# A change to a kernel

A Trainium2 kernel in raw Bass. Each change is traced through the code before it is run; then its result is given, and at the end why.

## The inputs

From the reference program:

~~~python
kernel_name = 'mk_flamingo_gated_d1_seqx_r4_4456f3'
~~~

The reference program's inputs, by name, type and shape:

~~~text
x: float32 [32, 112, 512]
ctx_512: float32 [32, 375, 128]
g_xattn: float32 [1]
g_ffn: float32 [1]
L0_xattn_Wq: float32 [2048, 512]
L0_xattn_w_kc_q: float32 [16, 128, 384]
L0_xattn_w_kc_kv: float32 [16, 128, 128]
L0_xattn_W_qr: float32 [16, 384, 64]
L0_xattn_W_kr: float32 [16, 128, 64]
L0_xattn_Wo: float32 [512, 2048]
L0_ffn_w1: float32 [2048, 512]
L0_ffn_w2: float32 [512, 2048]
~~~

## The kernel

This version passes the check below. Parts that the changes do not touch are left out, as marked.

~~~python
from contextlib import ExitStack
import numpy as np
import concourse.bass as bass
from concourse import mybir
F32 = mybir.dt.float32
BF16 = mybir.dt.bfloat16
F32R = mybir.dt.float32r
ALU = mybir.AluOpType
ACT = mybir.ActivationFunctionType
AX = mybir.AxisListType
P = 128
B, S, DM = 32, 112, 512
L, LJ = 375, 3
LP = L // LJ
H, K, DC, DQ, R = 16, 128, 128, 384, 64
HID = 2048
GB = 4
NG = B // GB
GT = GB * S
CH = 4
CW = CH * S
CPB = H // CH
NC = GB * CPB
KT = DM // P
HT = HID // P
# ... lines 26 to 43 left out
def program(nc, t):
    with ExitStack() as ctx:
        def sb(name, shape, dt=F32):
            return ctx.enter_context(nc.sbuf_tensor(name, shape, dt))
        ident = sb("ident", [P, P])
        gate_x = sb("gate_x", [P, 1])
        gate_f = sb("gate_f", [P, 1])
        bank = ctx.enter_context(nc.psum_tensor("bank", [P, 8, BANK], F32))
# ... lines 52 to 70 left out
        with ExitStack() as inner:
# ... lines 72 to 81 left out
            with ExitStack() as s:
                ffn(nc, t, w, s, ident, stat, rstd, root, halves, bank)
def rstd_steps(nc, dve, act_root, done, stat, halves, rstd, root):
    v, y, r = root[:, 0, :], root[:, 1, :], root[:, 2, :]
    for b in range(B):
        last = nc.vector.bn_aggr(stat[:, b, :], halves[:, b, :])
    last.then_inc(done, 1)
    dve.wait_ge(done, 1)
    nc.vector.tensor_scalar(v, stat[:, :, 1], EPS, None, ALU.add).then_inc(done, 1)
    dve.wait_ge(act_root, 1)
    nc.vector.reciprocal(r, y).then_inc(done, 1)
    dve.wait_ge(done, 3)
    nc.vector.tensor_tensor(r, v, r, ALU.mult).then_inc(done, 1)
    dve.wait_ge(done, 4)
    nc.vector.tensor_tensor(r, r, y, ALU.add).then_inc(done, 1)
    dve.wait_ge(done, 5)
    nc.vector.tensor_scalar(r, r, 0.5, None, ALU.mult).then_inc(done, 1)
    dve.wait_ge(done, 6)
    nc.vector.reciprocal(rstd[:, :], r).then_inc(done, 1)
    dve.wait_ge(done, 7)
def prepare(nc, t, w, s, ident, gate_x, gate_f, bank):
    def sb(name, shape, dt=F32):
        return s.enter_context(nc.sbuf_tensor(name, shape, dt))
    def sem(name):
        return s.enter_context(nc.semaphore(name))
# ... lines 107 to 111 left out
    kv_in = sb("kv_in", [P, 2, DC])
# ... lines 113 to 120 left out
    fixed_in, head_in = sem("fixed_in"), [sem("head_in0"), sem("head_in1")]
    x_got = [sem(f"x_got{i}") for i in range(GB)]
    stored, xT_kept = sem("wvo_stored"), sem("xT_kept")
    x_stat, x_step, x_rooted, normed, x_turned, x_high, x_read = (
        sem("x_stat"), sem("x_step"), sem("x_rooted"), sem("x_normed"), sem("x_turned"), sem("x_high"), sem("x_read"))
    turned, small_out, folded, head_done = sem("turned"), sem("small_out"), sem("folded"), sem("head_done")
    wq_high, wvo_high, kc_high, kc_done = sem("wq_high"), sem("wvo_high"), sem("kc_high"), sem("kc_done")
    wq_out, a_out, made = sem("wq_out"), sem("a_out"), sem("made")
# ... lines 129 to 131 left out
    def _(sp):
        sp.dma_start(ident[:, :], t["identity"][:, :]).then_inc(fixed_in, 16)
        sp.dma_start(gate_x[:, :], t["g_xattn"].rearrange("(a b) -> a b", a=1).to_broadcast((P, 1))).then_inc(fixed_in, 16)
        sp.dma_start(gate_f[:, :], t["g_ffn"].rearrange("(a b) -> a b", a=1).to_broadcast((P, 1))).then_inc(fixed_in, 16)
        def one(ap, h):
            return ap[bass.ds(h, 1), :, :].rearrange("a q r -> (a q) r")
        def load(hh, p):
# ... lines 139 to 156 left out
        for p in range(2):
            load(0, p)
        with sp.Fori(0, H // 2 - 1) as hh:
            for p in range(2):
                store(hh * 2 + p)
                load(hh + 1, p)
# ... lines 163 to 169 left out
    def _(pool):
# ... lines 171 to 173 left out
        pool.sem_inc(kc_done, 2)
        for b in range(GB):
            load_x(0, b)
        def body(hh, more):
            for p in range(2):
                h = hh * 2 + p
                high, low = (w["Wkq"][:, part, bass.ds(h, 1), :, :].rearrange("p a j q -> p (a j) q") for part in range(2))
                pool.wait_ge(head_in[p], (hh + 1) * (16 * HEAD_DMAS))
                nc.gpsimd.tensor_copy(high, kc_in[:, p, :, :]).then_inc(kc_high, 1)
                pool.wait_ge(kc_high, h + 1)
                nc.gpsimd.tensor_tensor(low, kc_in[:, p, :, :], high.bitcast(F32), ALU.subtract).then_inc(kc_done, 1)
            if more:
# ... lines 186 to 191 left out
    def _(pe):
        pe.wait_ge(fixed_in, 48)
        pe.sem_inc(head_done, 2)
        pe.sem_inc(x_turned, GB)
        with pe.Fori(0, H // 2) as hh:
            for p in range(2):
# ... lines 198 to 200 left out
                for i in range(KT):
                    mm = nc.tensor.transpose(bank[:, 0, i * P:(i + 1) * P], wq_in[:, p, i * P:(i + 1) * P], ident[:, :])
                mm.then_inc(turned, 1)
                for i in range(KT):
                    nc.tensor.transpose(bank[:, 1, i * P:(i + 1) * P], wo_in[:, p, i, :], ident[:, :])
                for j in range(3):
                    nc.tensor.transpose(bank[0:R, 2, j * P:(j + 1) * P], qr_in[:, p, j, :], ident[:, :])
                nc.tensor.transpose(bank[0:R, 2, DQ:DQ + P], kr_in[:, p, :], ident[:, :]).then_inc(turned, 1)
                pe.wait_ge(small_out, h * 2 + 2)
                pe.wait_ge(a_out, h + 1)
                for j in range(3):
                    mm = nc.tensor.matmul(bank[:, 3, j * P:(j + 1) * P], rT[:, p, j * P:(j + 1) * P], rT[:, p, DQ:DQ + P], start=True, stop=True)
                mm.then_inc(folded, 1)
                pe.wait_ge(made, h + 1)
                nc.tensor.matmul(bank[:, 4, :], kv_in[:, p, :], woT[:, :], start=True, stop=True).then_inc(head_done, 1)
            for b in range(GB):
# ... lines 217 to 219 left out
                for i in range(KT):
                    mm = nc.tensor.transpose(bank[:, 5 + b % 2, i * S:(i + 1) * S], rows[:, b, i * P:(i + 1) * P], ident[0:S, 0:S])
                mm.then_inc(x_turned, 1)
    def wqT(part, h):
        return w["WqT"][:, part, bass.ds(h, 1), :, :].rearrange("p a t k -> p (a t k)")
    @block.scalar
    def _(act):
# ... lines 227 to 229 left out
        act.sem_inc(stored, 16)
        act.sem_inc(xT_kept, 16)
        with act.Fori(0, H // 2) as hh:
            for p in range(2):
                h = hh * 2 + p
                act.wait_ge(turned, h * 2 + 1)
                nc.scalar.copy(wqT(0, h), bank[:, 0, :]).then_inc(wq_high, 1)
                act.wait_ge(folded, h + 1)
                nc.scalar.copy(w["A"][:, bass.ds(h, 1), :, :].rearrange("p a t k -> p (a t k)"), bank[:, 3, 0:DQ]).then_inc(a_out, 1)
                act.wait_ge(head_done, h + 3)
                act.wait_ge(stored, h * 16 + 16)
                nc.scalar.copy(wvo[:, 0, :], bank[:, 4, :]).then_inc(wvo_high, 1)
# ... lines 242 to 245 left out
            for b in range(GB):
                act.wait_ge(x_turned, hh * GB + (b + 1 + GB))
                nc.scalar.copy(xT[:, 0, :, b, :], bank[:, 5 + b % 2, 0:GT].rearrange("p (t s) -> p t s", t=KT)).then_inc(x_high, 1)
    @block.vector
    def _(dve):
        dve.sem_inc(wq_out, 1)
        dve.sem_inc(a_out, 1)
        dve.sem_inc(made, 1)
        dve.sem_inc(x_read, 2)
        with dve.Fori(0, H // 2) as hh:
            for p in range(2):
# ... lines 257 to 262 left out
                nc.vector.tensor_tensor(wqT(1, h), bank[:, 0, :], wqT(0, h).bitcast(F32), ALU.subtract).then_inc(wq_out, 1)
                dve.wait_ge(wvo_high, h + 1)
                nc.vector.tensor_tensor(wvo[:, 1, :], bank[:, 4, :], wvo[:, 0, :].bitcast(F32), ALU.subtract).then_inc(made, 1)
                if p == 0:
                    v, y, r = small[:, 0, :], small[:, 1, :], small[:, 2, :]
                    for b in range(GB):
                        dve.wait_ge(x_got[b], (hh + 1) * 16)
                        last = nc.vector.bn_stats(halves[:, b, :], rows[:, b, :])
                    last.then_inc(x_stat, 1)
                    dve.wait_ge(x_stat, hh + 1)
                    nc.vector.memset(v, EPS).then_inc(x_step, 1)
                    for b in range(GB):
                        last = nc.vector.bn_aggr(stat[:, b, :], halves[:, b, :])
                    last.then_inc(x_step, 1)
                    dve.wait_ge(x_step, hh * 8 + 2)
                    nc.vector.tensor_tensor(v, stat[:, :, 1], v, ALU.add).then_inc(x_step, 1)
            dve.wait_ge(x_rooted, hh + 1)
            nc.vector.reciprocal(r, y).then_inc(x_step, 1)
            dve.wait_ge(x_step, hh * 8 + 4)
            nc.vector.tensor_tensor(r, v, r, ALU.mult).then_inc(x_step, 1)
            dve.wait_ge(x_step, hh * 8 + 5)
            nc.vector.tensor_tensor(r, r, y, ALU.add).then_inc(x_step, 1)
            dve.wait_ge(x_step, hh * 8 + 6)
            nc.vector.tensor_scalar(r, r, 0.5, None, ALU.mult).then_inc(x_step, 1)
            dve.wait_ge(x_step, hh * 8 + 7)
            nc.vector.reciprocal(small[:, 3, :], r).then_inc(x_step, 1)
            dve.wait_ge(x_step, hh * 8 + 8)
            for b in range(GB):
                nc.vector.tensor_scalar(rows[:, b, :], rows[:, b, :], stat[:, b, 0:1], small[:, 3, b:b + 1],
                                        ALU.subtract, ALU.mult).then_inc(normed, 1)
            for b in range(GB):
                dve.wait_ge(x_high, hh * GB + (b + 1))
                nc.vector.tensor_tensor(xT[:, 1, :, b, :], bank[:, 5 + b % 2, 0:GT].rearrange("p (t s) -> p t s", t=KT),
                                        xT[:, 0, :, b, :].bitcast(F32), ALU.subtract).then_inc(x_read, 1)
def project(nc, t, w, s, bank):
    def sb(name, shape, dt=F32):
        return s.enter_context(nc.sbuf_tensor(name, shape, dt))
    def sem(name):
        return s.enter_context(nc.semaphore(name))
# ... lines 302 to 307 left out
    table_in, xnT_got = sem("table_in"), sem("xnT_got")
    kept = [sem("absorbed_kept0"), sem("absorbed_kept1")]
    q_made, q_high_ready, qT_ready, big_made, swap_ready, part_done = (
        sem("q_made"), sem("q_high_ready"), sem("qT_ready"), sem("big_made"), sem("swap_ready"), sem("part_done"))
    summed, eff_made, eff_ready = sem("rope_summed"), sem("eff_made"), sem("eff_ready")
# ... lines 313 to 326 left out
    def _(pool):
# ... lines 328 to 330 left out
        def body(g, more):
            for h in range(H):
                if more and h == H - 2:
# ... lines 334 to 336 left out
                for m, j in enumerate(ORDER):
                    pool.wait_ge(part_done, (g * H + h) * 3 + (m + 1))
                    nc.gpsimd.tensor_tensor(r[:, 0, j, :], r[:, 0, j, :], r[:, 1, j, :], ALU.add).then_inc(summed, 1)
# ... lines 340 to 344 left out
    def _(pe):
# ... lines 346 to 349 left out
        def xn(part, i):
            return xnT[:, part, i, :, :].rearrange("p b s -> p (b s)")
        def project_head(g, h):
# ... lines 353 to 355 left out
            for i in range(KT):
                mm = three(bank[:, 6, 0:GT], w["WqT"][:, 0, h, i, :], w["WqT"][:, 1, h, i, :], xn(0, i), xn(1, i),
                           i == 0, i == KT - 1)
            mm.then_inc(q_made, 1)
        def enlarge(g, h):
# ... lines 361 to 363 left out
            for j in range(3):
                mm = three(bank[:, 3 * (h % 2) + j, 0:GT], w["Wkq"][:, 0, h, j, :], w["Wkq"][:, 1, h, j, :],
                           q_high[:, h % 2, :], q_low[:, :], True, True)
            mm.then_inc(big_made, 1)
        def absorb(g, h):
            pe.wait_ge(eff_ready, g * H + (h + 1))
            for m, j in enumerate(ORDER):
                pe.wait_ge(summed, (g * H + h) * 3 + (m + 1))
                mm = nc.tensor.matmul(bank[:, 7, 0:GT], w["A"][:, h, j, :], rope[:, h % 2, 0, j, :], start=(m == 0), stop=(m == 2))
            mm.then_inc(eff_made, 1)
# ... lines 374 to 382 left out
    def _(act):
        act.sem_inc(eff_ready, 1)
        act.sem_inc(kept[0], 16)
        act.sem_inc(kept[1], 16)
        with act.Fori(0, NG) as g:
            for h in range(H + 3):
                if h < H:
# ... lines 390 to 392 left out
                    nc.scalar.copy(q_high[:, h % 2, :], bank[:, 6, 0:GT]).then_inc(q_high_ready, 1)
                if h >= 3:
# ... lines 395 to 397 left out
                    nc.scalar.copy(absorbed[:, k % 2, :], bank[:, 7, 0:GT]).then_inc(eff_ready, 1)
                if 1 <= h <= H:
                    k = h - 1
                    act.wait_ge(big_made, g * H + h)
                    nc.scalar.copy(rope[0:64, k % 2, 1, 1, :], bank[64:128, 3 * (k % 2) + 1, 0:GT])
                    nc.scalar.copy(rope[64:128, k % 2, 1, 1, :], bank[0:64, 3 * (k % 2) + 1, 0:GT]).then_inc(swap_ready, 1)
    @block.vector
    def _(dve):
        dve.sem_inc(qT_ready, 1)
        dve.wait_ge(table_in, 32)
        def table(tab, a, b, n):
            return tab[:, a:b, :].rearrange("p j (a s) -> p j a s", a=1).to_broadcast((P, n, GB, S))
        def rotate(g, h):
            big, r = bank[:, 3 * (h % 2):3 * (h % 2) + 3, 0:GT].rearrange("p j (b s) -> p j b s", b=GB), rope[:, h % 2, :, :, :]
            dve.wait_ge(big_made, g * H + (h + 1))
            if h >= 2:
                dve.wait_ge(eff_made, g * H + (h - 1))
            def part(kind, j, src, tab):
                return nc.vector.tensor_tensor(r[:, kind, j:j + 1, :].rearrange("p j (b s) -> p j b s", b=GB),
                                               src, table(tab, j, j + 1, 1), ALU.mult)
            part(0, 0, big[:, 0:1, :, :], cos_q)
            part(1, 0, big[:, 2:3, :, :], sin_q).then_inc(part_done, 1)
            part(0, 2, big[:, 2:3, :, :], cos_q)
            part(1, 2, big[:, 0:1, :, :], sin_q).then_inc(part_done, 1)
            dve.wait_ge(swap_ready, g * H + (h + 1))
            part(0, 1, big[:, 1:2, :, :], cos_q)
            part(1, 1, r[:, 1, 1:2, :].rearrange("p j (b s) -> p j b s", b=GB), sin_q).then_inc(part_done, 1)
        with dve.Fori(0, NG) as g:
            for h in range(H + 3):
                if h < H:
                    dve.wait_ge(q_high_ready, g * H + (h + 1))
                    if h >= 1:
                        dve.wait_ge(big_made, g * H + h)
                    nc.vector.tensor_tensor(q_low[:, :], bank[:, 6, 0:GT], q_high[:, h % 2, :].bitcast(F32), ALU.subtract).then_inc(qT_ready, 1)
                if 1 <= h <= H:
                    rotate(g, h - 1)
def attend(nc, t, w, s, ident, gate_x, halves, bank):
    def sb(name, shape, dt=F32):
        return s.enter_context(nc.sbuf_tensor(name, shape, dt))
    def sem(name):
# ... lines 438 to 471 stand in the diff
    x1_kept = [sem(f"xk{b}") for b in range(GB)]
    block = s.enter_context(nc.Block())
    def score_tiles(i):
# ... lines 475 to 486 stand in the diff
        with eng.Fori(0, NG - 1) as g:
            body(g, True)
        body(NG - 1, False)
    @block.sync
    def _(sp):
        def load_q(g, c):
            sp.dma_start(QC[:, c * CH:(c + 1) * CH, :, :].rearrange("p h b s -> p h (b s)"),
                         t["absorbed"][bass.ds(g * H + c * CH, CH), :, :].rearrange("h p c -> p h c")).then_inc(q_got[c], 16)
        def body(g, more):
            for b in range(GB):
                sp.wait_ge(x1_ready, g * GB + (b + 1))
                sp.dma_start(x_res[:, b, :], t["x"][bass.ds(g * GB + b, 1), :, :].rearrange(
                    "a s d -> (a s) d")).then_inc(res_got[b], 16)
            if more:
                for c in range(CPB):
                    sp.wait_ge(part_low, g * H + (c + 1) * CH)
                    load_q(g + 1, c)
            for b in range(GB):
                sp.wait_ge(x1_ready, g * GB + (b + 5))
                sp.dma_start(t["x1"][bass.ds(g * GB + b, 1), :, :].rearrange("a s d -> (a s) d"),
                             x1[:, b, :]).then_inc(x1_kept[b], 16)
        for tab, name in ((cos_k, "cos_k"), (sin_k, "sin_k")):
            sp.dma_start(tab[:, :, :], t[name][:, :, :]).then_inc(fixed_in, 16)
        for c in range(CPB):
            load_q(0, c)
        groups(sp, body)
        for q in range(GB):
            sp.wait_ge(x1_kept[q], 16 * (NG + 1))
    @block.gpsimd
    def _(pool):
        def load_kv(n):
            pool.dma_start(kv_raw[:, :, :], t["ctx_512"][bass.ds(n, 1), :, :].rearrange(
                "a (p j) d -> (a p) j d", j=LJ)).then_inc(kv_got, 16)
        def sines(n):
            pool.wait_ge(kv_got, n * 16 + 16)
# ... lines 522 to 534 stand in the diff
        def q_rest(g, i):
            pool.wait_ge(q_high, g * NC + (i + 1))
            nc.gpsimd.tensor_tensor(q_parts[:, i % 2, 1, :, :], chunk(i), q_parts[:, i % 2, 0, :, :].bitcast(F32),
                                    ALU.subtract).then_inc(q_ready, 1)
        def body(g, more):
# ... lines 540 to 575 stand in the diff
            pe.wait_ge(q_ready, g * NC + (i + 1))
# ... lines 577 to 583 stand in the diff
                c_high, c_low = (flat(q_parts[:, i % 2, part, :, :]) for part in range(2))
                nc.tensor.matmul(out, k_high, c_high, start=True, stop=False, skip_group_check=True)
                nc.tensor.matmul(out, k_high, c_low, start=False, stop=False, skip_group_check=True)
                mm = nc.tensor.matmul(out, k_low, c_high, start=False, stop=False, skip_group_check=True)
            mm.then_inc(scored, 1)
        def turn_max(g, i, more):
# ... lines 590 to 599 stand in the diff
        def add_shift(g, i):
            pe.wait_ge(shift_ready, g * NC + (i + 1))
            for j in range(LJ):
# ... lines 603 to 645 stand in the diff
                for m in range(KT):
                    high, low = (w["Wvo"][:, h, part, m * P:(m + 1) * P] for part in range(2))
                    c_high, c_low = (ctx_parts[:, h % 2, part, :] for part in range(2))
                    nc.tensor.matmul(bank[:, m, 0:GT], high, c_high, start=(h == 0), stop=False)
                    nc.tensor.matmul(bank[:, m, 0:GT], high, c_low, start=False, stop=False)
                    mm = nc.tensor.matmul(bank[:, m, 0:GT], low, c_high, start=False, stop=(h == H - 1))
                mm.then_inc(part_used, 1)
            mm = None
            pe.wait_ge(outT_ready, g * 2 + 2)
            for b in range(GB):
# ... lines 656 to 719 stand in the diff
        def low(g, h):
            dve.wait_ge(part_high, g * H + (h + 1))
            nc.vector.tensor_tensor(ctx_parts[:, h % 2, 1, :], QC[:, h, :, :].rearrange("p b s -> p (b s)"),
                                    ctx_parts[:, h % 2, 0, :].bitcast(F32), ALU.subtract).then_inc(part_low, 1)
        def kvT_rest(g, b):
# ... lines 725 to 765 stand in the diff
            nc.vector.tensor_copy(outT[:, 2:4, :], bank[:, 2:4, 0:GT]).then_inc(outT_ready, 1)
            for b in range(GB):
                n = g * GB + b
                dve.wait_ge(out_turned, n + 1)
                dve.wait_ge(res_got[b], g * 16 + 16)
                dve.wait_ge(x1_kept[b], g * 16 + 16)
                nc.vector.scalar_tensor_tensor(x1[:, b, :], bank[0:S, 4 + b, :], gate_x[0:S, :], x_res[:, b, :],
# ... lines 773 to 779 stand in the diff
    def sb(name, shape, dt=F32):
        return s.enter_context(nc.sbuf_tensor(name, shape, dt))
    def sem(name):
        return s.enter_context(nc.semaphore(name))
    IN = 4
    ident_b = sb("ident_b", [P, P], BF16)
    ones_f = sb("ones_f", [P, P])
    w_in = sb("w_in", [P, IN, HID])
    magnitude = sb("magnitude", [P, HID])
    low = sb("low", [P, 2, HID], BF16)
    tern = sb("tern", [P, 2, HID], BF16)
    total = sb("total", [P, IN, 1])
    scale = sb("scale", [P, IN, 3])
    diag = sb("diag", [P, 2, P])
    w_got = [sem(f"wg{i}") for i in range(IN)]
    summed, scale_step, low_ready, tern_ready, w_turned, w_out, row_made, row_out, ident_set = (
        sem("summed"), sem("scale_step"), sem("low_ready"), sem("tern_ready"), sem("w_turned"), sem("w_out"),
        sem("row_made"), sem("row_out"), sem("ident_set"))
    NT = KT + HT
    block = s.enter_context(nc.Block())
    def tile_of(n):
        return (HID if n < KT else DM), n % 2
    @block.sync
    def _(sp):
        for n in range(NT):
            width = tile_of(n)[0]
# ... lines 806 to 810 left out
    def _(pool):
        for n in range(NT):
# ... lines 813 to 816 left out
            nc.gpsimd.tensor_scalar(low[:, q, 0:width], w_in[:, n % IN, 0:width], scale[:, n % IN, 2:3], None,
                                    ALU.is_lt).then_inc(low_ready, 1)
    @block.vector
    def _(dve):
        nc.vector.memset(ones_f[:, :], 1.0)
        nc.vector.tensor_copy(ident_b[:, :], ident[:, :]).then_inc(ident_set, 1)
        for n in range(NT + 2):
            if n < NT:
                sc = scale[:, n % IN, :]
                dve.wait_ge(summed, n + 1)
                nc.vector.tensor_scalar(sc[:, 0:1], total[:, n % IN, :], 1.0 / tile_of(n)[0], 1e-5, ALU.mult, ALU.max).then_inc(scale_step, 1)
                dve.wait_ge(scale_step, 3 * n + 1)
                nc.vector.tensor_scalar(sc[:, 1:2], sc[:, 0:1], 0.5, None, ALU.mult).then_inc(scale_step, 1)
                nc.vector.tensor_scalar(sc[:, 2:3], sc[:, 0:1], -0.5, None, ALU.mult).then_inc(scale_step, 1)
            if 1 <= n <= NT:
# ... lines 832 to 835 left out
                nc.vector.tensor_scalar(diag[:, q, :], ident[:, :], scale[:, k % IN, 0:1], None, ALU.mult)
                dve.wait_ge(low_ready, k + 1)
                nc.vector.scalar_tensor_tensor(tern[:, q, 0:width], w_in[:, k % IN, 0:width], scale[:, k % IN, 1:2],
                                               low[:, q, 0:width], ALU.is_gt, ALU.subtract).then_inc(tern_ready, 1)
            if n >= 2:
# ... lines 841 to 843 left out
                if k < KT:
                    nc.vector.tensor_scalar(w["w2s"][:, k * P:(k + 1) * P], bank[:, 6 + q, 0:P], gate_f[:, :], None, ALU.mult).then_inc(row_out, 1)
# ... lines 846 to 848 left out
    def _(pe):
        pe.wait_ge(ident_set, 1)
        for n in range(NT):
# ... lines 852 to 860 left out
            nc.tensor.matmul(bank[:, 6 + q, 0:P], ones_f[:, :], diag[:, q, :], start=True, stop=True).then_inc(row_made, 1)
    @block.scalar
    def _(act):
        seen = 0
        for step in range(NT + 2):
# ... lines 866 to 878 left out
            if n < KT:
                for half in range(2):
                    last = nc.scalar.copy(w["w2T"][:, half * 8:half * 8 + 8, n * P:(n + 1) * P],
                                          bank[:, 3 * q + half, :].bitcast(BF16).rearrange("p (i c) -> p i c", c=P))
            else:
                m = n - KT
                last = nc.scalar.copy(w["w1T"][:, :, m * P:(m + 1) * P],
                                      bank[:, 3 * q, 0:BANK // 2].bitcast(BF16).rearrange("p (i c) -> p i c", c=P))
            last.then_inc(w_out, 1)
def ffn(nc, t, w, s, ident, stat, rstd, root, halves, bank):
    def sb(name, shape, dt=F32):
        return s.enter_context(nc.sbuf_tensor(name, shape, dt))
    def sem(name):
        return s.enter_context(nc.semaphore(name))
    RING = 4
# ... lines 894 to 903 left out
    shift = sb("ln_shift", [S, B])
    z = sb("z", [S, 2, DM])
    low = sb("minus_magic", [P, 1])
    x_got = [sem(f"f_xg{i}") for i in range(RING)]
    kept = [sem(f"f_k{i}") for i in range(RING)]
    root_done, root_step, shift_ready = sem("f_root_done"), sem("f_root_step"), sem("f_shift")
    y_ready, y_step, y_quant, y_turned, yT_ready = (
        sem("y_ready"), sem("y_step"), sem("y_quant"), sem("y_turned"), sem("yT_ready"))
    hid_made, hid_ready, gelu_done, h_maxed, h_step, h_quant, h_turned, hT_even, hT_odd = (
        sem("hid_made"), sem("hid_ready"), sem("gelu_done"), sem("h_maxed"), sem("h_step"), sem("h_quant"),
        sem("h_turned"), sem("hT_even"), sem("hT_odd"))
    z_made, z_ready, out_ready = sem("z_made"), sem("z_ready"), sem("out_ready")
# ... lines 916 to 932 left out
    def chunk(q):
        return slice(q * BANK, (q + 1) * BANK)
# ... lines 935 to 951 left out
    def _(pool):
        pool.sem_inc(out_ready, 4)
        for q in range(RING):
            pool.sem_inc(kept[q], 16)
        def step(i, o):
            n, r = tile(i, o - 1), (o - 1) % RING
            if n is not None:
                pool.wait_ge(z_ready, n + 2)
                pool.wait_ge(kept[r], turn(i, o - 1) * 16)
                nc.gpsimd.tensor_tensor(out[:, r, :], z[:, (o - 1) % 2, :], x1[:, r, :], ALU.add).then_inc(out_ready, 1)
        pipeline(pool, step)
    @block.vector
    def _(dve):
        nc.vector.memset(low[:, :], -MAGIC).then_inc(shift_ready, 1)
        dve.sem_inc(yT_ready, 1)
        dve.sem_inc(hid_ready, 4)
        dve.sem_inc(hT_even, 1)
        dve.sem_inc(z_ready, 1)
        rstd_steps(nc, dve, root_done, root_step, stat, halves, rstd, root)
        nc.vector.scalar_tensor_tensor(shift[:, :], stat[:, :, 0], -1.0, rstd[:, :], ALU.mult, ALU.mult).then_inc(shift_ready, 1)
        def made(b, bo, q):
            dve.wait_ge(hid_made, b * NQ + (q + 1))
            nc.vector.scalar_tensor_tensor(hid[:, bo % 2, chunk(q)], bank[0:S, q, :], top[:, bo % RING, 1:2],
                                           w["w1s"][0:S, chunk(q)], ALU.mult, ALU.mult).then_inc(hid_ready, 1)
        def maxed(b, bo, q):
            dve.wait_ge(gelu_done, b * NQ + (q + 1))
            nc.vector.tensor_reduce(h_top[:, bo % RING, q:q + 1], hid[:, bo % 2, chunk(q)], AX.X, ALU.max,
                                    apply_absolute_value=True).then_inc(h_maxed, 1)
        def turned(c, co, q):
            dve.wait_ge(h_turned, c * NQ + (q + 1))
            nc.vector.tensor_scalar(hT[:, co % 2, 4 * q:4 * q + 4, :], bank[:, 4, 0:GT].rearrange("p (i s) -> p i s", i=4),
                                    MAGIC, None, ALU.subtract).then_inc(hT_even, 1)
        def step(i, o):
# ... lines 985 to 995 left out
            if a is not None:
                m = top[:, ao % RING, :]
                dve.wait_ge(y_ready, a + 1)
                nc.vector.tensor_reduce(m[:, 0:1], y[:, ao % 2, :], AX.X, ALU.max, apply_absolute_value=True).then_inc(y_step, 1)
                dve.wait_ge(y_step, a * 3 + 1)
                nc.vector.tensor_scalar(m[:, 1:2], m[:, 0:1], 1e-5, 1.0 / 127.0, ALU.max, ALU.mult).then_inc(y_step, 1)
                dve.wait_ge(y_step, a * 3 + 2)
                nc.vector.reciprocal(m[:, 2:3], m[:, 1:2]).then_inc(y_step, 1)
            if b is not None:
# ... lines 1005 to 1009 left out
                nc.vector.tensor_reduce(m[:, 4:5], m[:, 0:4], AX.X, ALU.max).then_inc(h_step, 1)
                dve.wait_ge(h_step, b * 3 + 1)
                nc.vector.tensor_scalar(m[:, 5:6], m[:, 4:5], 1e-5, 1.0 / 127.0, ALU.max, ALU.mult).then_inc(h_step, 1)
                dve.wait_ge(h_step, b * 3 + 2)
                nc.vector.reciprocal(m[:, 6:7], m[:, 5:6]).then_inc(h_step, 1)
            if c is not None:
                turned(c, co, 2)
            if a is not None:
                dve.wait_ge(y_turned, a + 1)
                nc.vector.tensor_scalar(yT[:, ao % 2, :, :], bank[:, 6, 0:GT].rearrange("p (i s) -> p i s", i=KT),
                                        MAGIC, None, ALU.subtract).then_inc(yT_ready, 1)
            if d is not None:
                dve.wait_ge(z_made, d + 1)
                dve.wait_ge(out_ready, d + 3)
                nc.vector.scalar_tensor_tensor(z[:, do % 2, :], bank[0:S, 7, :], h_top[:, do % RING, 5:6], w["w2s"][0:S, :],
                                               ALU.mult, ALU.mult).then_inc(z_ready, 1)
        pipeline(dve, step)
    @block.scalar
    def _(act):
        act.sem_inc(hT_odd, 1)
        act.wait_ge(root_step, 2)
        nc.scalar.activation(root[:, 1, :], root[:, 0, :], ACT.Sqrt).then_inc(root_done, 1)
        act.wait_ge(shift_ready, 2)
        def quant(c, co, q):
            if q == 0:
                act.wait_ge(h_step, c * 3 + 3)
            part = hid[:, co % 2, chunk(q)]
            nc.scalar.activation(part, part, ACT.Copy, bias=MAGIC, scale=h_top[:, co % RING, 6:7]).then_inc(h_quant, 1)
        def gelu(b, bo, q):
            act.wait_ge(hid_ready, b * NQ + (q + 5))
            part = hid[:, bo % 2, chunk(q)]
            nc.scalar.activation(part, part, ACT.Gelu_apprx_tanh).then_inc(gelu_done, 1)
        def turned(c, co, q):
            act.wait_ge(h_turned, c * NQ + (q + 1))
            nc.scalar.activation(hT[:, co % 2, 4 * q:4 * q + 4, :], bank[:, 5, 0:GT].rearrange("p (i s) -> p i s", i=4),
                                 ACT.Identity, bias=low[:, :]).then_inc(hT_odd, 1)
        def step(i, o):
# ... lines 1047 to 1050 left out
            for q in range(NQ):
# ... lines 1052 to 1055 left out
                if q == 1 and a is not None:
                    act.wait_ge(x_got[ao % RING], turn(i, ao) * 16)
                    nc.scalar.activation(y[:, ao % 2, :], x1[:, ao % RING, :], ACT.Identity, bias=shift[:, bass.ds(a, 1)],
                                         scale=rstd[:, bass.ds(a, 1)]).then_inc(y_ready, 1)
                if q == 2 and c is not None:
                    turned(c, co, 1)
            if a is not None:
                act.wait_ge(y_step, a * 3 + 3)
                nc.scalar.activation(y_q[:, ao % 2, :], y[:, ao % 2, :], ACT.Copy, bias=MAGIC,
                                     scale=top[:, ao % RING, 2:3]).then_inc(y_quant, 1)
# ... lines 1066 to 1069 left out
    def _(pe):
        def first(i, o, b, q):
# ... lines 1072 to 1074 left out
            for k in range(KT):
                mm = nc.tensor.matmul(bank[0:S, q, :], yT[:, o % 2, k, :], w["w1T"][:, k, chunk(q)],
                                      start=(k == 0), stop=(k == KT - 1))
            mm.then_inc(hid_made, 1)
        def turn_hid(i, o, c, q):
            pe.wait_ge(h_quant, c * NQ + (q + 1))
            pe.wait_ge(hT_odd if q % 2 else hT_even, c * 2 + (q // 2 + 1))
            for k in range(4):
                mm = nc.tensor.transpose(bank[:, 4 + q % 2, k * S:(k + 1) * S],
                                         hid[:, o % 2, (4 * q + k) * P:(4 * q + k + 1) * P], ident[0:S, 0:S])
            mm.then_inc(h_turned, 1)
        def second(i, o, d, q):
# ... lines 1087 to 1090 left out
            for k in range(4 * q, 4 * q + 4):
                mm = nc.tensor.matmul(bank[0:S, 7, :], hT[:, o % 2, k, :], w["w2T"][:, k, :], start=(k == 0), stop=(k == HT - 1))
            if q == NQ - 1:
                mm.then_inc(z_made, 1)
        def step(i, o):
# ... lines 1096 to 1110 left out
            if a is not None:
                pe.wait_ge(y_quant, a + 1)
                pe.wait_ge(yT_ready, a + 1)
                for k in range(KT):
                    mm = nc.tensor.transpose(bank[:, 6, k * S:(k + 1) * S], y_q[:, o % 2, k * P:(k + 1) * P], ident[0:S, 0:S])
                mm.then_inc(y_turned, 1)
# ... lines 1117 to 1138 left out
~~~

## The check

Each version is built for the chip and then run in the instruction-level simulator with its race detector on. The run must end, and the outputs must be finite and agree with the reference within bounds. A version can fail by a data race, a semaphore race, a deadlock, NaN or inf, wrong values, a read of memory that it has not written, or a refusal by the build. The simulator fills memory that was never written with NaN and refuses most reads of bytes that still belong to an earlier tile.

## Change 1, to the kernel above

~~~diff
--- before.py
+++ after.py
@@ -438,34 +438,31 @@
         return s.enter_context(nc.semaphore(name))
     cos_k, sin_k = sb("cos_k_sb", [LP, LJ, DC]), sb("sin_k_sb", [LP, LJ, DC])
     ones_b = sb("ones_b", [P, P], BF16)
-    ones_f = sb("a_ones_f", [P, P])
-    ones_r = sb("ones_r", [LP, P], F32R)
     QC = sb("QC", [P, H, GB, S])
     ctx_parts = sb("ctx_parts", [P, 2, 2, GT], F32R)
     outT = sb("outT", [P, KT, GT])
     q_parts = sb("q_parts", [P, 2, 2, CH, S], F32R)
     kv_raw = sb("kv_raw", [LP, LJ, DC])
     kv_tmp = sb("kv_tmp", [LP, LJ, DC])
-    kv_rot = sb("kv_rot", [LP, LJ, DC])
-    kv_parts = sb("kv_parts", [LP, 2, 2, LJ, DC], F32R)
+    kv_sb = sb("kv_sb", [LP, 2, LJ, DC + 1])
     kvT_parts = sb("kvT_parts", [P, 2, 2, LJ, LP], F32R)
     top3 = sb("top3", [LP, 2, CH, S])
     neg_max = sb("neg_max", [S, 2, CH])
     shift = sb("shift", [S, 2, CH, S], BF16)
-    probs = sb("probs", [LP, LJ, CW])
-    p_parts = sb("p_parts", [LP, 2, 2, LJ, CW], F32R)
-    r_sum = sb("r_sum", [P, 2, CW])
+    probs = sb("probs", [LP, 2, LJ, CW])
+    ctx_n = sb("ctx_n", [S, 2, CH // 2, DC])
+    r_sum = sb("r_sum", [S, 2, CH // 2])
     x_res = sb("x_res", [S, GB, DM])
     x1 = sb("x1_rows", [S, GB, DM])
     fixed_in, wvo_got, ones_set = sem("fixed_in2"), sem("wvo_got"), sem("ones_set")
     q_got = [sem(f"q_got{c}") for c in range(CPB)]
     q_high, q_ready = sem("q_part_high"), sem("q_part_ready")
-    kv_got, kv_step, kv_ready, kv_high, kv_low = sem("kv_got"), sem("kv_step"), sem("kv_ready"), sem("kv_high"), sem("kv_low")
+    kv_got, kv_step, kv_ready = sem("kv_got"), sem("kv_step"), sem("kv_ready")
     kv_turned, kvT_high, kvT_ready = sem("kv_turned"), sem("kvT_high"), sem("kvT_ready")
     scored, top3_ready, top3_turned, max_ready, shift_ready, shifted = (
         sem("scored"), sem("top3_ready"), sem("top3_turned"), sem("max_ready"), sem("shift_ready"), sem("shifted"))
-    exp_done, p_high, p_low, sums_made, sum_read, ctx_made, ctx_ready = (
-        sem("exp_done"), sem("p_high"), sem("p_low"), sem("sums_made"), sem("sum_read"), sem("ctx_made"), sem("ctx_ready"))
+    probs_ready, ctx_made, sum_read, ctx_ready, ctx_turned, ctxT_ready = (
+        sem("probs_ready"), sem("ctx_made"), sem("sum_read"), sem("ctx_ready"), sem("ctx_turned"), sem("ctxT_ready"))
     part_high, part_low, part_used = sem("part_high"), sem("part_low"), sem("part_used")
     out_made, outT_ready, out_turned, x1_ready = sem("out_made"), sem("outT_ready"), sem("out_turned"), sem("x1_ready")
     res_got = [sem(f"rg{b}") for b in range(GB)]
@@ -475,12 +472,17 @@
         return bank[0:LP, 3 * (i % 2):3 * (i % 2) + LJ, 0:CW]
     top3_T = bank[0:S, 7, 0:CH * P].rearrange("p (u l) -> p u l", u=CH)[:, :, 0:LP]
     kvT_out = bank[:, 7, 0:L].rearrange("p (j l) -> p j l", j=LJ)
+    ctx_out = bank[0:S, 6, 0:(CH // 2) * (DC + 1)].rearrange("p (u c) -> p u c", c=DC + 1)
+    CREDIT = 2 * CPB
     TURN = CPB - 2
     def next_batch(i, more, step):
         return i < NC and i % CPB == step and (i < NC - CPB or more)
     def chunk(i):
         b, h = i // CPB, CH * (i % CPB)
         return QC[:, h:h + CH, b, :]
+    def halves_of(i, e):
+        b, h = i // CPB, CH * (i % CPB) + e * (CH // 2)
+        return QC[:, h:h + CH // 2, b, :]
     def flat(ap):
         return ap.rearrange("p u s -> p (u s)")
     def groups(eng, body):
@@ -522,13 +524,13 @@
             half = DC // 2
             nc.gpsimd.tensor_tensor(kv_tmp[:, :, 0:half], kv_raw[:, :, half:DC], sin_k[:, :, 0:half], ALU.mult)
             nc.gpsimd.tensor_tensor(kv_tmp[:, :, half:DC], kv_raw[:, :, 0:half], sin_k[:, :, half:DC], ALU.mult).then_inc(kv_step, 1)
-        def cosines(n, load):
+        def cosines(n, q, load, wait=True):
             pool.wait_ge(kv_step, n * 2 + 1)
             nc.gpsimd.tensor_tensor(kv_raw[:, :, :], kv_raw[:, :, :], cos_k[:, :, :], ALU.mult).then_inc(kv_step, 1)
             pool.wait_ge(kv_step, n * 2 + 2)
-            pool.wait_ge(kv_turned, n + 1)
-            pool.wait_ge(kv_low, n + 1)
-            nc.gpsimd.tensor_tensor(kv_rot[:, :, :], kv_raw[:, :, :], kv_tmp[:, :, :], ALU.add).then_inc(kv_ready, 1)
+            if wait:
+                pool.wait_ge(ctx_made, n * CREDIT)
+            nc.gpsimd.tensor_tensor(kv_sb[:, q, :, 0:DC], kv_raw[:, :, :], kv_tmp[:, :, :], ALU.add).then_inc(kv_ready, 1)
             if load:
                 pool.wait_ge(kv_ready, n + 1)
                 load_kv(n + 1)
@@ -540,36 +542,28 @@
             for i in range(NC + 1):
                 if i + 1 < NC:
                     q_rest(g, i + 1)
-                if i >= 1:
-                    k = i - 1
-                    for j in range(LJ):
-                        pool.wait_ge(p_high, (g * NC + k) * LJ + (j + 1))
-                        nc.gpsimd.tensor_tensor(p_parts[:, k % 2, 1, j, :], probs[:, j, :],
-                                                p_parts[:, k % 2, 0, j, :].bitcast(F32), ALU.subtract).then_inc(p_low, 1)
                 if next_batch(i, more, 0):
                     sines(g * GB + (i // CPB + 1))
                 if next_batch(i, more, 1):
-                    cosines(g * GB + (i // CPB + 1), more or i // CPB < GB - 2)
+                    cosines(g * GB + (i // CPB + 1), (i // CPB + 1) % 2, more or i // CPB < GB - 2)
             if more:
                 q_rest(g + 1, 0)
         load_kv(0)
         for h in range(0, H, 4):
             pool.dma_start(w["Wvo"][:, h:h + 4, :, :], t["wvo"][h:h + 4].rearrange("h p k d -> p h k d")).then_inc(wvo_got, 16)
         pool.wait_ge(fixed_in, 32)
-        pool.sem_inc(kv_turned, 1)
-        pool.sem_inc(kv_low, 1)
-        pool.sem_inc(p_low, LJ)
+        nc.gpsimd.memset(kv_sb[:, :, :, DC:DC + 1], 1.0).then_inc(ones_set, 1)
         sines(0)
-        cosines(0, True)
+        cosines(0, 0, True, wait=False)
         q_rest(0, 0)
         groups(pool, body)
     @block.tensor
     def _(pe):
-        pe.sem_inc(ctx_made, 2)
+        pe.sem_inc(ctx_made, CREDIT)
         def turn_kv(g, b):
             pe.wait_ge(kv_ready, g * GB + (b + 1))
             for j in range(LJ):
-                mm = nc.tensor.transpose(kvT_out[:, j, :], kv_rot[:, j, :], ident[0:LP, 0:LP])
+                mm = nc.tensor.transpose(kvT_out[:, j, :], kv_sb[:, b % 2, j, 0:DC], ident[0:LP, 0:LP])
             mm.then_inc(kv_turned, 1)
         def score(g, i):
             b, c = i // CPB, i % CPB
@@ -577,7 +571,7 @@
             if c == 0:
                 pe.wait_ge(kvT_ready, g * GB + (b + 1))
             if i >= 2:
-                pe.wait_ge(exp_done, (g * NC + (i - 1)) * LJ)
+                pe.wait_ge(probs_ready, g * NC + (i - 1))
             for j in range(LJ):
                 out = score_tiles(i)[:, j, :]
                 k_high, k_low = (kvT_parts[:, b % 2, part, j, :] for part in range(2))
@@ -590,10 +584,8 @@
             if i == 0:
                 pe.wait_ge(x1_ready, g * GB + GB)
             pe.wait_ge(top3_ready, g * NC + (i + 1))
-            if i >= 2:
-                pe.wait_ge(sum_read, g * NC + (i - 1))
-            if next_batch(i, more, TURN):
-                pe.wait_ge(kvT_ready, g * GB + (i // CPB + 2))
+            if i >= 3:
+                pe.wait_ge(ctxT_ready, g * (2 * NC) + (2 * i - 4))
             for u in range(CH):
                 mm = nc.tensor.transpose(top3_T[:, u, :], top3[:, i % 2, u, :], ident[0:LP, 0:LP])
             mm.then_inc(top3_turned, 1)
@@ -603,43 +595,45 @@
                 mm = nc.tensor.matmul(score_tiles(i)[:, j, :], ones_b[0:S, 0:LP], flat(shift[:, i % 2, :, :]),
                                       start=False, stop=True, skip_group_check=True)
             mm.then_inc(shifted, 1)
-        def sums(g, i):
-            pe.wait_ge(p_low, (g * NC + (i + 1)) * LJ + LJ)
-            if i >= 1:
-                pe.wait_ge(sum_read, g * NC + i)
-            pe.wait_ge(max_ready, g * NC + min(i + 2, NC))
-            for part in range(2):
+        def context(g, i, e):
+            pe.wait_ge(probs_ready, g * NC + (i + 1))
+            if 2 * i + e:
+                pe.wait_ge(ctx_ready, g * (2 * NC) + (2 * i + e))
+            for u in range(CH // 2):
+                a = (e * (CH // 2) + u) * S
                 for j in range(LJ):
-                    mm = nc.tensor.matmul(bank[:, 7, 0:CW], ones_r[:, :], p_parts[:, i % 2, part, j, :],
-                                          start=(part == 0 and j == 0), stop=(part == 1 and j == LJ - 1))
-            mm.then_inc(sums_made, 1)
-        def context(g, i):
-            b = i // CPB
-            if i % CPB == 0:
-                pe.wait_ge(kv_low, g * GB + (b + 2))
-            if i >= 1:
-                pe.wait_ge(ctx_ready, g * NC + i)
-            for j in range(LJ):
-                k_high, k_low = (kv_parts[:, b % 2, part, j, :] for part in range(2))
-                p_hi, p_lo = (p_parts[:, i % 2, part, j, :] for part in range(2))
-                nc.tensor.matmul(bank[:, 6, 0:CW], k_high, p_hi, start=(j == 0), stop=False)
-                nc.tensor.matmul(bank[:, 6, 0:CW], k_high, p_lo, start=False, stop=False)
-                mm = nc.tensor.matmul(bank[:, 6, 0:CW], k_low, p_hi, start=False, stop=(j == LJ - 1))
+                    mm = nc.tensor.matmul(ctx_out[:, u, :], probs[:, i % 2, j, a:a + S], kv_sb[:, (i // CPB) % 2, j, :],
+                                          start=(j == 0), stop=(j == LJ - 1), skip_group_check=True)
             mm.then_inc(ctx_made, 1)
+        def turn_context(g, i, e):
+            n = 2 * i + e
+            pe.wait_ge(ctx_ready, g * (2 * NC) + (n + 1))
+            if n:
+                pe.wait_ge(ctxT_ready, g * (2 * NC) + n)
+            for u in range(CH // 2):
+                mm = nc.tensor.transpose(bank[:, 7, u * S:(u + 1) * S], ctx_n[:, e, u, :], ident[0:S, 0:S])
+            mm.then_inc(ctx_turned, 1)
         def body(g, more):
-            for i in range(NC + 2):
+            for i in range(NC + 3):
                 if i < NC:
                     score(g, i)
+                if i >= 3:
+                    pe.wait_ge(max_ready, g * NC + min(i, NC))
+                    turn_context(g, i - 3, 1)
                 if 1 <= i <= NC:
                     add_shift(g, i - 1)
-                if i >= 2:
-                    sums(g, i - 2)
-                    context(g, i - 2)
-                if next_batch(i, more, TURN):
-                    pe.wait_ge(sum_read, g * NC + (i - 1))
-                    turn_kv(g, i // CPB + 1)
+                if 2 <= i < NC + 2:
+                    context(g, i - 2, 0)
                 if i < NC:
                     turn_max(g, i, more)
+                if 2 <= i < NC + 2:
+                    context(g, i - 2, 1)
+                pe.wait_ge(max_ready, g * NC + min(i + 1, NC))
+                if next_batch(i, more, TURN):
+                    turn_kv(g, i // CPB + 1)
+                    pe.wait_ge(kvT_ready, g * GB + (i // CPB + 2))
+                if 2 <= i < NC + 2:
+                    turn_context(g, i - 2, 0)
             pe.wait_ge(wvo_got, 16 * (H // 4))
             for h in range(H):
                 pe.wait_ge(part_low, g * H + (h + 1))
@@ -656,64 +650,68 @@
                 for m in range(KT):
                     mm = nc.tensor.transpose(bank[0:S, 4 + b, m * P:(m + 1) * P], outT[:, m, b * S:(b + 1) * S], ident[:, :])
                 mm.then_inc(out_turned, 1)
-        pe.wait_ge(ones_set, 3)
+        pe.wait_ge(ones_set, 1)
         turn_kv(0, 0)
         groups(pe, body)
     @block.scalar
     def _(act):
         def kvT_lead(g, b):
-            act.wait_ge(kv_turned, g * GB + (b + 2))
+            act.wait_ge(kv_turned, g * GB + (b + 1))
             nc.scalar.copy(kvT_parts[:, b % 2, 0, :, :], kvT_out).then_inc(kvT_high, 1)
-        def kv_lead(g, b):
-            act.wait_ge(kv_ready, g * GB + (b + 1))
-            if b:
-                act.wait_ge(ctx_made, g * NC + (CPB * (b - 1) + 2))
-            nc.scalar.copy(kv_parts[:, b % 2, 0, :, :], kv_rot[:, :, :]).then_inc(kv_high, 1)
         def q_lead(g, i):
             if i < CPB:
                 act.wait_ge(q_got[i], g * 16 + 16)
             if i >= 2:
                 act.wait_ge(scored, g * NC + (i - 1))
             nc.scalar.copy(q_parts[:, i % 2, 0, :, :], chunk(i)).then_inc(q_high, 1)
+        def norm_context(g, i, e):
+            n = 2 * i + e
+            act.wait_ge(sum_read, g * (2 * NC) + (n + 1))
+            if n >= 2:
+                act.wait_ge(ctx_turned, g * (2 * NC) + (n - 1))
+            for u in range(CH // 2):
+                last = nc.scalar.activation(ctx_n[:, e, u, :], ctx_out[:, u, 0:DC], ACT.Copy, scale=r_sum[:, e, u:u + 1])
+            last.then_inc(ctx_ready, 1)
+        def copy_context(g, i, e):
+            act.wait_ge(ctx_turned, g * (2 * NC) + (2 * i + e + 1))
+            nc.scalar.copy(halves_of(i, e), bank[:, 7, 0:(CH // 2) * S].rearrange("p (h s) -> p h s", h=CH // 2)).then_inc(ctxT_ready, 1)
         def high(g, h):
-            act.wait_ge(ctx_ready, g * NC + (NC - CPB + h // CH + 1))
+            act.wait_ge(ctxT_ready, g * (2 * NC) + (2 * (NC - CPB) + h // (CH // 2) + 1))
             if h >= 2:
                 act.wait_ge(part_used, g * H + (h - 1))
             nc.scalar.copy(ctx_parts[:, h % 2, 0, :], QC[:, h, :, :].rearrange("p b s -> p (b s)")).then_inc(part_high, 1)
         def body(g, more):
-            for i in range(NC + 2):
+            for i in range(NC + 3):
                 if i + 1 < NC:
                     q_lead(g, i + 1)
+                if i >= 3:
+                    copy_context(g, i - 3, 1)
                 if 1 <= i <= NC:
                     k = i - 1
                     act.wait_ge(shifted, g * NC + (k + 1))
-                    act.wait_ge(ctx_made, g * NC + (k + 1))
-                    for j in range(LJ):
-                        act.wait_ge(p_low, (g * NC + k) * LJ + (j + 1))
-                        nc.scalar.activation(probs[:, j, :], score_tiles(k)[:, j, :], ACT.Exp).then_inc(exp_done, 1)
-                        act.wait_ge(exp_done, (g * NC + k) * LJ + (j + 1))
-                        nc.scalar.copy(p_parts[:, k % 2, 0, j, :], probs[:, j, :]).then_inc(p_high, 1)
+                    act.wait_ge(ctx_made, (g * NC + k) * 2 + (CREDIT - 2))
+                    nc.scalar.activation(probs[:, k % 2, :, :], score_tiles(k), ACT.Exp).then_inc(probs_ready, 1)
+                if 2 <= i < NC + 2:
+                    norm_context(g, i - 2, 0)
+                    norm_context(g, i - 2, 1)
                 if next_batch(i, more, TURN):
-                    kv_lead(g, i // CPB + 1)
                     kvT_lead(g, i // CPB + 1)
-                if i >= NC:
-                    high(g, i - NC)
+                if 2 <= i < NC + 2:
+                    copy_context(g, i - 2, 0)
+                if i > NC:
+                    high(g, i - NC - 1)
             for h in range(2, H):
                 high(g, h)
             if more:
                 q_lead(g + 1, 0)
             act.wait_ge(part_used, g * H + H)
             nc.scalar.copy(outT[:, 0:2, :], bank[:, 0:2, 0:GT]).then_inc(outT_ready, 1)
-        kv_lead(0, 0)
         kvT_lead(0, 0)
         q_lead(0, 0)
         groups(act, body)
     @block.vector
     def _(dve):
-        nc.vector.memset(ones_b[:, :], 1.0).then_inc(ones_set, 1)
-        nc.vector.memset(ones_f[:, :], 1.0).then_inc(ones_set, 1)
-        dve.wait_ge(ones_set, 2)
-        nc.vector.tensor_copy(ones_r[:, :], ones_f[0:LP, :]).then_inc(ones_set, 1)
+        nc.vector.memset(ones_b[:, :], 1.0)
         dve.sem_inc(x1_ready, 4)
         for b in range(GB):
             dve.sem_inc(x1_kept[b], 16)
@@ -725,41 +723,33 @@
             dve.wait_ge(kvT_high, g * GB + (b + 1))
             nc.vector.tensor_tensor(kvT_parts[:, b % 2, 1, :, :], kvT_out, kvT_parts[:, b % 2, 0, :, :].bitcast(F32),
                                     ALU.subtract).then_inc(kvT_ready, 1)
-        def kv_rest(g, b):
-            dve.wait_ge(kv_high, g * GB + (b + 1))
-            nc.vector.tensor_tensor(kv_parts[:, b % 2, 1, :, :], kv_rot[:, :, :], kv_parts[:, b % 2, 0, :, :].bitcast(F32),
-                                    ALU.subtract).then_inc(kv_low, 1)
+        def invert(g, i, e):
+            dve.wait_ge(ctx_made, g * (2 * NC) + (2 * i + e + 1 + CREDIT))
+            nc.vector.reciprocal(r_sum[:, e, :], ctx_out[:, :, DC]).then_inc(sum_read, 1)
         def body(g, more):
             for i in range(NC + 2):
-                if 1 <= i <= NC:
-                    k = i - 1
-                    dve.wait_ge(top3_turned, g * NC + (k + 1))
-                    nc.vector.tensor_reduce(neg_max[:, k % 2, :], top3_T, AX.X, ALU.max, negate=True).then_inc(max_ready, 1)
-                    dve.wait_ge(max_ready, g * NC + (k + 1))
-                    if k >= 2:
-                        dve.wait_ge(shifted, g * NC + (k - 1))
-                    nc.vector.tensor_tensor(
-                        shift[:, k % 2, :, :], ident[0:S, 0:S].rearrange("p (a s) -> p a s", a=1).to_broadcast((S, CH, S)),
-                        neg_max[:, k % 2, :].rearrange("p (u a) -> p u a", a=1).to_broadcast((S, CH, S)),
-                        ALU.mult).then_inc(shift_ready, 1)
                 if i < NC:
                     dve.wait_ge(scored, g * NC + (i + 1))
                     nc.vector.tensor_reduce(flat(top3[:, i % 2, :, :]), score_tiles(i).rearrange("p j c -> p c j"),
                                             AX.X, ALU.max).then_inc(top3_ready, 1)
-                if i == NC + 1:
-                    low(g, 0)
-                    low(g, 1)
                 if i >= 2:
-                    k = i - 2
-                    dve.wait_ge(sums_made, g * NC + (k + 1))
-                    nc.vector.reciprocal(r_sum[:, k % 2, :], bank[:, 7, 0:CW]).then_inc(sum_read, 1)
-                    dve.wait_ge(ctx_made, g * NC + (k + 3))
-                    dve.wait_ge(sum_read, g * NC + (k + 1))
-                    nc.vector.tensor_tensor(chunk(k), bank[:, 6, 0:CW].rearrange("p (h s) -> p h s", h=CH),
-                                            r_sum[:, k % 2, :].rearrange("p (h s) -> p h s", h=CH), ALU.mult).then_inc(ctx_ready, 1)
+                    invert(g, i - 2, 0)
+                if i < NC:
+                    dve.wait_ge(top3_turned, g * NC + (i + 1))
+                    nc.vector.tensor_reduce(neg_max[:, i % 2, :], top3_T, AX.X, ALU.max, negate=True).then_inc(max_ready, 1)
+                    dve.wait_ge(max_ready, g * NC + (i + 1))
+                    if i >= 2:
+                        dve.wait_ge(shifted, g * NC + (i - 1))
+                    nc.vector.tensor_tensor(
+                        shift[:, i % 2, :, :], ident[0:S, 0:S].rearrange("p (a s) -> p a s", a=1).to_broadcast((S, CH, S)),
+                        neg_max[:, i % 2, :].rearrange("p (u a) -> p u a", a=1).to_broadcast((S, CH, S)),
+                        ALU.mult).then_inc(shift_ready, 1)
+                if i >= 2:
+                    invert(g, i - 2, 1)
                 if next_batch(i, more, TURN):
-                    kv_rest(g, i // CPB + 1)
                     kvT_rest(g, i // CPB + 1)
+            for h in range(2):
+                low(g, h)
             for h in range(2, H):
                 low(g, h)
             dve.wait_ge(part_used, g * H + H)
@@ -773,7 +763,6 @@
                                                ALU.mult, ALU.add).then_inc(x1_ready, 1)
                 dve.wait_ge(x1_ready, n + 5)
                 nc.vector.bn_stats(halves[:, bass.ds(n, 1), :].rearrange("p a c -> p (a c)"), x1[:, b, :])
-        kv_rest(0, 0)
         kvT_rest(0, 0)
         groups(dve, body)
 def quantise(nc, t, w, s, ident, gate_f, bank):
~~~

### Trace

1. Hunks in order.
- Buffers: ones_f, ones_r, kv_rot, kv_parts, p_parts go. kv_sb [125,2,3,129] F32, ctx_n [112,2,2,128] and r_sum [112,2,2] come, and probs gains two slots.
- Semaphores: kv_high, kv_low, exp_done, p_high, p_low, sums_made go; probs_ready, ctx_turned, ctxT_ready come.
- Views: ctx_out (bank 6, two runs of 129), CREDIT = 8, halves_of.
- Pool: cosines writes kv_sb, gated by ctx_made; the p_low work goes; a memset fills column DC.
- PE: context is transposed (probs stationary, kv_sb moving) in halves e; turn_context goes through bank 7; body is reordered.
- ACT: one Exp per chunk, then norm_context and copy_context; `high` waits on ctxT_ready.
- DVE: ones_b memset loses its increment; invert replaces the normalising multiply; kv_rest goes.

2. Constants: CPB=4, NC=16, CH=4, S=112, LJ=3, TURN=2. Removed bytes per partition include p_parts 21504 and kv_parts 6144; added are about 5376 (probs), 3096 and 2048. Space shrinks.

3. Operands. `probs[:, i % 2, j, a:a + S]` is [125,112] and `kv_sb[..., j, :]` is [125,129], so the output is [112,129] fp32. Two runs take 258 of 512 columns in bank 6. Does u=1's start harm u=0? The Trainium skill's PSUM page says the first matmul clears bits of the bank, not data; u=0 has finished j=0..2 by then. Its data stays. Exp reads [125,3,448] over three banks; the advanced-details page allows several banks in one read, and DVE's top3 reduce reads the same view. The transposes are fp32 to fp32 with matching identities: [112,128] to [128,112].

4. Who writes column 128 of kv_sb? `memset(kv_sb[:, :, :, DC:DC + 1], 1.0).then_inc(ones_set, 1)`, and PE has `wait_ge(ones_set, 1)`. cosines writes only `0:DC`, so the ones survive in both slots. ones_b is memset without an increment; does PE read it early? add_shift waits for shift_ready, raised by a later DVE instruction, and VectorE is a strict FIFO with several waits in between. Its first read follows.

5. kv_sb reuse. cosines for batch n waits ctx_made ≥ 8n; with 8 credited, 8(n-1) real halves are done, which is all of batches 0..n-2. Slot n%2 was last used by batch n-2. n=0 skips the wait; n=1 meets it by credit. For g, i=13: n=4g+4, real count 32g+24, meaning context(11,1), in PE iteration 13. Can that be reached while Pool blocks? Pool has already done q_rest(14); PE iteration 13 needs only q_ready for chunk 13. It can. Slot parity agrees: cosines uses (i//CPB+1)%2, turn_kv b%2, context (i//CPB)%2; batch 4 lands in slot 0, as does batch 0 of the next group.

6. Removed credits. kv_turned lost its sem_inc, and kvT_lead's wait dropped from b+2 to b+1: first turn_kv gives 1, wait 1. For b=4: wait 4g+5, the fifth turn of that run. These agree. kvT_parts slot reuse: at i=6, b=2 overwrites slot 0, last scored by chunk 3; ACT has waited shifted for chunk 5. Ordered.

7. probs slots. exp(k) waits ctx_made ≥ 2(16g+k)+6, thus 2k-2 real halves in the group, contexts through k-2. Slot k%2 was read by context(k-2). For k=0 of g=1: 30 real halves, contexts through 14 of the old group. Score(i) waits probs_ready i-1, exp(i-2), the last reader of its banks. Both exact.

8. Bank 6. context half n waits ctx_ready ≥ n, so norm n-1 has read it; invert n waits ctx_made n+1+8; norm n waits sum_read n+1. DVE and ACT read it in turn, so no collision. r_sum[e] is overwritten by invert n only after ctx_made n+1, after norm n-1 and so n-2. ctx_n[e]: norm n waits ctx_turned ≥ n-1, half n-2 turned. At n=0 of a new group the bank's last reader is the x1 step (bank 6, b=2); turn_max(0) waited x1_ready 4g+4, which with the initial 4 is every earlier x1 step.

9. Bank 7 has three users: can two meet? Iteration 3: turn_context(0,1) waits max_ready 3 and ctxT_ready 1. turn_max(3) waits ctxT_ready 2, so copy(0,1) is done. Then max_ready 4, then turn_context(1,0), with ctxT_ready 2. Iteration 6: after max_ready 7, turn_kv writes; `pe.wait_ge(kvT_ready, g * GB + (i // CPB + 2))` holds PE until ACT and DVE have both read, then turn_context(4,0). Iteration 2: turn_max(2) follows max_ready 2; turn_kv follows max_ready 3; turn_context(0,0) follows kvT_ready. Iterations 17 and 18: turn_context(14,1), (15,0), (15,1), each after the previous ctxT_ready. turn_max(0) at g=0 follows turn_kv(0,0), whose readers score(0) awaited through kvT_ready 1.

10. Is there a cycle? Take iteration i=6.
- PE: score(6) needs exp(4), done in ACT iteration 5. turn_context(3,1) needs norm(3,1) and copy(3,0), both ACT iteration 5. add_shift(5) needs DVE iteration 5. context(4,0) needs exp(4).
- ACT: copy(3,1) comes first, then exp(5) after add_shift(5), then norm(4,0), needing invert(4,0), which DVE runs after top3(6).
- PE: turn_max(6) needs top3(6) and copy(3,1); context(4,1) needs norm(4,0). DVE: max(6), then invert(4,1). ACT: norm(4,1), then kvT_lead after turn_kv, which waits only for max(6). DVE: kvT_rest after kvT_lead. PE: turn_context(4,0); ACT copies it.
Every arrow points backwards in time. Tail: ACT i=17 high(0) waits ctxT_ready 25, supplied by copy(12,0), long done. DVE's low(0) comes after invert(15,1); PE iteration 18 needs only ACT. No cycle.

11. `high(h)` counts: 24 + h//2 + 1; h=2 needs 26, copy(12,1), which covers heads 2 and 3 for b=3. h=15 needs 32. halves_of starts at head 4(i%4)+2e with two heads. ACT writing QC chunks: Pool's q_rest read them before q_ready, and PE's score waited that. load_q waits part_low, unchanged. Out banks 0 to 3 are written after part_low, past the last exp.

12. DVE reordering: shift[i%2] waits shifted i-1, add_shift(i-2); top3[i%2] is reused after top3_turned of i-2 was awaited in iteration i-2. neg_max to shift keeps its max_ready wait. Sums: column 128 of the fp32 product is the sum of probs over 375 rows, per (s, head), which is the row scale of ctx_n; mathematically the old ratio, now in full fp32.

13. Weighing: no fault emerged. The riskiest new access is turn_context sharing bank 7 with top3_T and kvT_out, closed by PE's max_ready waits, turn_max's ctxT_ready 2i-4 and the kvT_ready wait after turn_kv. Remaining doubt lies in lines left out and builder checks. The forecast is that this version will pass.

Verdict before the run: it passes the check (chance of passing: 84 in 100).

### Result

The version passed the check.

## Why change 1 passed

A near version read memory that it had not written, or went out of bounds:

~~~text
RuntimeError: Attempt to read data for sbuf tensor ctx_parts (id: 42) accessed memory that's potentially conflicting with
  - Wkq (line 54, 
~~~

From that version to this one:

~~~diff
--- before.py
+++ after.py
@@ -682,5 +682,5 @@
             nc.scalar.copy(ctx_parts[:, h % 2, 0, :], QC[:, h, :, :].rearrange("p b s -> p (b s)")).then_inc(part_high, 1)
         def body(g, more):
-            for i in range(NC + 2):
+            for i in range(NC + 3):
                 if i + 1 < NC:
                     q_lead(g, i + 1)
~~~

The fragile place is ACT's loop tail. Work that lags by three iterations needs i = 18, and only `for i in range(NC + 3)` (NC = 16) reaches it. There `copy_context(g, i - 3, 1)` copies half (15,1), and `high(g, i - NC - 1)` runs as high(1), the first write of `ctx_parts[:, 1, 0, :]`; high(0) ran at i = 17.

The near version differs only in ACT's `range(NC + 2)`, which ends at i = 17. ACT then goes from high(0) straight to `for h in range(2, H)`. high(2) needs ctxT_ready 26 and part_used 1, both available, and writes slot 0. It raises part_high to 2, which satisfies `dve.wait_ge(part_high, g * H + (h + 1))` for low(1). low(1) then reads slot 1, unwritten. The message names a read of `ctx_parts` whose bytes still conflict with `Wkq`, an earlier tensor; that low(1) is the reader is likely, since the message does not name the instruction.

The rule comes from the code: part_high counts calls and does not say which head was written, so every head must be called in order. The refusal of stale bytes is the check's rule.

Behind that, ctxT_ready would stop at 31 in the first group while high(14) needs 32, a hang (not run).

On a chip. No chip run of this version is shown, and a pass in the simulator leaves that open.

The trace in hindsight. The forecast was right. Steps 9 to 11 decided it, but none counted ACT's own trips: step 11 has "h=15 needs 32" without naming i = 18 as the trip that supplies the 32nd copy and high(1).

False steps:
- Step 1: "probs gains two slots". It goes from one to two, a gain of one. "invert replaces the normalising multiply" is wrong too: DVE already took the reciprocal, and the multiply moves to ACT's norm_context.
- Step 9: "Bank 7 has three users". The out transposes into `bank[0:S, 4 + b, ...]` with b = 3 are a fourth; they follow the outT_ready wait, hence the last context copy.
- Step 10: "turn_kv, which waits only for max(6)". It also waits `kv_ready`. "PE iteration 18 needs only ACT" omits the max_ready 16 wait, a DVE count already met. "copy(3,1) comes first" skips q_lead(7), which ACT runs before it and whose wait, scored 6, is already met.

The simulator pass settles the open doubt over left-out lines and builder checks for the check only.

To carry over. When a software-pipelined loop gains a stage with a longer lag, count the last trip of each engine's loop and confirm that every lagged call, and every call feeding a counting semaphore, still happens once and in order.
